# A change to a kernel

A Trainium2 kernel in raw Bass. Each change is traced through the code before it is run; then its result is given, and at the end why.

## The inputs

From the reference program:

~~~python
kernel_name = 'mk_conv_preact_d4_conv_nchw256_3a5a90'
~~~

The reference program's inputs, by name, type and shape:

~~~text
x: float32 [2, 256, 56, 56]
L0_conv_qkv_w: float32 [768, 256]
L0_conv_qkv_b: float32 [768]
L0_conv_proj_w: float32 [256, 256]
L0_conv_proj_b: float32 [256]
L0_conv_relative_bias: float32 [169, 8]
L1_conv_kernel: float32 [4, 4]
L2_conv_cfc: float32 [256, 2]
L2_conv_theta_w: float32 [128, 256]
L2_conv_theta_b: float32 [128]
L2_conv_phi_w: float32 [128, 256]
L2_conv_phi_b: float32 [128]
L2_conv_g_w: float32 [128, 256]
L2_conv_g_b: float32 [128]
L2_conv_out_w: float32 [256, 128]
L2_conv_out_b: float32 [256]
L3_conv_Wq: float32 [128, 256]
L3_conv_Wk: float32 [128, 256]
L3_conv_Wv: float32 [128, 256]
L3_conv_Wo: float32 [256, 128]
L3_conv_base_w: float32 [1, 1]
L3_conv_spline_w: float32 [1, 1, 8]
L3_conv_spline_scaler: float32 [1, 1]
~~~

## The kernel

This version passes the check below. Parts that the changes do not touch are left out, as marked.

~~~python
from contextlib import ExitStack, contextmanager
import numpy as np
import concourse.bass as bass
from concourse import mybir
F32 = mybir.dt.float32
ALU = mybir.AluOpType
ACT = mybir.ActivationFunctionType
AX = mybir.AxisListType
P = 128
B = 2
HALVES = 2
UNITS = B * HALVES
IMG = 56
L = IMG * IMG
CHUNK = 8 * IMG
CHUNKS = L // CHUNK
# ... lines 17 to 22 left out
TILE = 2 * IMG
TILES = L // TILE
# ... lines 25 to 37 left out
BIAS_ROW = (WS * WIN + 6 * WIN) * HEADS0
CORNER_PIX = (0, 48 * IMG + 1, 7 * IMG + 6, 55 * IMG + 7)
HEADS3 = 4
HD3 = 32
QT3 = 64
TILES3 = L // QT3
HALF = L // 2
SUB = HALF // 4
KNOT_H = 2.4
KNOT_IN, KNOT_OUT = 1.2, 3.6
W_QKV, W_PROJ, W_THETA, W_PHI, W_G, W_OUT, W_Q3, W_K3, W_V3, W_O3, W_BLOCKS = \
# ... lines 49 to 86 left out
def signals(nc, tag):
    with ExitStack() as st:
        made = []
        def make(name):
            made.append(st.enter_context(nc.semaphore(f"{name}_{tag}")))
# ... lines 92 to 95 left out
            def _(sp):
                for s in made:
                    sp.sem_clear(s)
class OnChip:
    pass
def conv_preact_kernel(nc, x, qkv_w, qkv_b, proj_w, proj_b, rel_bias, fir, cfc, theta_w, theta_b,
                       phi_w, phi_b, g_w, g_b, out_w, out_b, wq3, wk3, wv3, wo3, base_w, spline_w,
                       spline_scaler, mask_dram, spline_m, out):
    with ExitStack() as ctx:
        def sb(name, shape):
            return ctx.enter_context(nc.sbuf_tensor(name, shape, F32))
        m = OnChip()
        m.X = sb("X", [P, UNITS, L])
        m.WT = sb("WT", [P, W_BLOCKS, P])
        m.ident = sb("ident", [P, P])
# ... lines 111 to 139 left out
def load_and_turn(nc, m, a):
    with ExitStack() as st:
        sem = st.enter_context(signals(nc, "load"))
        wnat = st.enter_context(nc.sbuf_tensor("wnat", [P, W_BLOCKS, P], F32))
        turned = [st.enter_context(nc.psum_tensor(f"turned{i}", [P, 4, P], F32)) for i in range(2)]
# ... lines 145 to 196 left out
            def _(pe):
                pe.wait_ge(tables_made, 5)
                pe.wait_ge(w_loaded, 160)
                for n in range(W_BLOCKS // 4):
                    if n >= 2:
                        pe.wait_ge(w_copied, n - 1)
                    for j in range(4):
                        t = pe.transpose(turned[n % 2][:, j, :], wnat[:, 4 * n + j, :], m.ident[:, :])
                    t.then_inc(w_turned, 1)
            @block.vector
            def _(dve):
                for n in range(W_BLOCKS // 4):
                    dve.wait_ge(w_turned, n + 1)
                    dve.tensor_copy(m.WT[:, 4 * n:4 * n + 4, :], turned[n % 2][:, :, :]).then_inc(w_copied, 1)
                dve.wait_ge(w_copied, W_BLOCKS // 4)
def group_norm_stats(nc, m, tag):
    with ExitStack() as st:
        sem = st.enter_context(signals(nc, tag))
        sb = lambda name, shape: st.enter_context(nc.sbuf_tensor(name + tag, shape, F32))
# ... lines 216 to 224 left out
        chain, moments, grouped, var_ready, std_ready = (sem(n) for n in ("gn_chain", "gn_moments", "gn_grouped", "gn_var", "gn_std"))
# ... lines 226 to 229 left out
                def link(ins):
                    done[0] += 1
                    ins.then_inc(chain, 1)
# ... lines 233 to 257 left out
            def _(pe):
                pe.wait_ge(moments, 2)
                pe.matmul(gp[:, :], m.group[:, :], e2[:, :, :].rearrange("p u s -> p (u s)"), start=True, stop=True).then_inc(grouped, 1)
            @block.scalar
            def _(act):
                act.wait_ge(var_ready, 1)
                act.activation(gstd[:, :], geps[:, :], ACT.Sqrt).then_inc(std_ready, 1)
                act.wait_ge(std_ready, 1)
def bias_rows0(nc, m, bias_dram):
    with ExitStack() as st:
        sem = st.enter_context(signals(nc, "bias"))
        rows = [st.enter_context(nc.sbuf_tensor(f"bias_rows{k}", [P, BIAS_ROW], F32)) for k in range(2)]
# ... lines 270 to 274 left out
            def _(pool):
                pool.memset(m.onehot[:, :], 0.0).then_inc(table, 1)
                pool.wait_ge(table, 1)
                pool.affine_select(out=m.onehot[:, :], in_=m.onehot[:, :], compare_op=ALU.not_equal, fill=1.0, base=-ONEHOT_OFF,
                                   pattern=[[1, ONEHOT_W]], channel_multiplier=-1).then_inc(table, 1)
# ... lines 280 to 296 left out
            def _(dve):
                for k, (u0, nu) in enumerate(blocks):
                    dve.wait_ge(laid_out, k + 1)
                    dve.tensor_copy(rows[k][0:nu, :], rp[k][0:nu, 0:BIAS_ROW]).then_inc(copied, 1)
            @block.sync
            def _(sp):
                for k, (u0, nu) in enumerate(blocks):
                    sp.wait_ge(copied, k + 1)
                    sp.dma_start(bias_dram[u0:u0 + nu, :], rows[k][0:nu, :]).then_inc(stored, 16)
                sp.wait_ge(stored, 32)
def attention0(nc, m, b, mask_dram, bias_dram):
    scale = float(HD0) ** -0.5
    with ExitStack() as outer:
        keep = lambda name, shape: outer.enter_context(nc.sbuf_tensor(f"{name}_{b}", shape, F32))
# ... lines 311 to 320 left out
        sem = st.enter_context(signals(nc, f"p0_{b}"))
# ... lines 322 to 325 left out
            def _(dve):
                for i in range(HALVES):
                    u = HALVES * b + i
                    dve.tensor_scalar(xn[:, i, :], m.X[:, u, :], m.rstd[:, u:u + 1], m.nbias[:, u:u + 1], ALU.mult, ALU.add).then_inc(normed, 1)
                dve.tensor_scalar(qb[:, :], m.qkvb[:, 0:2], scale, None, ALU.mult).then_inc(qb_ready, 1)
                dve.memset(O[:, :, :], 0.0).then_inc(cleared, 1)
            @block.gpsimd
            def _(pool):
                pool.memset(Q[:, :, GRID * GRID:PAIR0 + 6], 0.0).then_inc(cleared, 1)
                pool.memset(Q[:, :, CORNER0 - 6:CORNER0], 0.0).then_inc(cleared, 1)
            @block.tensor
            def _(pe):
                pe.wait_ge(normed, HALVES)
                for n in range(HALVES * CHUNKS):
                    k, o = n // HALVES, n % HALVES
                    if n >= 4:
                        pe.wait_ge(q_placed, n - 3)
                    for i in range(HALVES):
                        mm = pe.matmul(qp[n % 4][:, :, :].rearrange("p r c -> p (r c)"), m.WT[:, W_QKV + 2 * o + i, :],
                                       xn[:, i, CHUNK * k:CHUNK * (k + 1)], start=(i == 0), stop=(i == HALVES - 1))
                    mm.then_inc(q_made, 1)
# ... lines 347 to 373 left out
def row_pairs0(nc, m, b, xn, Q, O, mask_dram, bias_dram):
    with ExitStack() as st:
        sem = st.enter_context(signals(nc, f"a0_{b}"))
        sb = lambda name, shape: st.enter_context(nc.sbuf_tensor(f"{name}_{b}", shape, F32))
        ps = lambda name, shape: st.enter_context(nc.psum_tensor(f"{name}_{b}", shape, F32))
# ... lines 379 to 382 left out
        rows = [sb(f"rows{r}", [TILE, BIAS_ROW]) for r in range(2)]
# ... lines 384 to 387 left out
        scp = ps("scp", [P, 4, 512])
# ... lines 389 to 408 left out
        with nc.Block() as block:
            @block.sync
            def _(sp):
                def load(eng, t, r, turn):
                    eng.wait_ge(masked, t + 1)
                    eng.dma_start(mask[r][:, :], mask_dram[bass.ds(t, 1)].rearrange("t p c -> p (t c)")).then_inc(tables_loaded[r], 16)
                    eng.wait_ge(bias_ready, t + 1)
                    for q in range(2):
                        eng.dma_start(rows[r][q * IMG:(q + 1) * IMG, :], bias_dram[bass.ds(2 * t + GRID * q, IMG), :]).then_inc(tables_loaded[r], 16)
                ramp(sp, load, nothing)
# ... lines 419 to 455 left out
            def _(pe):
                def front(eng, t, r, turn):
# ... lines 458 to 470 left out
                    for f in range(HALVES):
                        for h in range(4):
                            rows = slice(HD0 * h, HD0 * (h + 1))
                            mm = eng.matmul(scp[0:TILE, h, f * COLS:(f + 1) * COLS], kt[r][rows, f, :], qt[r][rows, f, :], start=True, stop=True)
                    mm.then_inc(scores_made, 1)
                def back(eng, t, r, turn):
                    eng.wait_ge(masked, t + 3)
                    eng.wait_ge(o_added, HALVES * (t + 1))
                    for f in range(HALVES):
                        for h in range(4):
                            rows = slice(HD0 * h, HD0 * (h + 1))
# ... lines 482 to 509 left out
def border0(nc, m, b, xn, Q, O):
    with ExitStack() as st:
        sem = st.enter_context(signals(nc, f"a0_{b}"))
        sb = lambda name, shape: st.enter_context(nc.sbuf_tensor(f"{name}_{b}", shape, F32))
        ps = lambda name, shape: st.enter_context(nc.psum_tensor(f"{name}_{b}", shape, F32))
# ... lines 515 to 527 left out
        q_zeroed, eb_made, eb_ready, mask_made, xe_ready, qe_ready, kv_made, kv_ready, s_made, s_masked, a_ready, o_made, o_placed = (
# ... lines 529 to 532 left out
        with nc.Block() as block:
            @block.gpsimd
            def _(pool):
# ... lines 536 to 539 left out
                left, right = emask[:, :, 1, :], emask[:, :, 0, :]
# ... lines 541 to 545 left out
            def _(act):
                def group(eng, g, n, width, nq, xsrc, qat):
                    eng.activation(xe[:, :, 0:n * width].rearrange("p f (n w) -> p f n w", n=n), xsrc, ACT.Copy).then_inc(xe_ready, 1)
                    for h in range(4):
                        rows = slice(HD0 * h, HD0 * (h + 1))
# ... lines 551 to 561 left out
                for h in range(4):
                    rows = slice(HD0 * h, HD0 * (h + 1))
# ... lines 564 to 568 left out
            def _(pe):
# ... lines 570 to 579 left out
                def group(eng, g, n, width, nq, xe_count):
# ... lines 581 to 602 left out
                    for w in range(n):
                        for f in range(HALVES):
                            for h in range(4):
                                rows = slice(HD0 * h, HD0 * (h + 1))
# ... lines 607 to 646 left out
def project_out0(nc, m, b, O):
    with ExitStack() as st:
        sem = st.enter_context(signals(nc, f"p0_{b}"))
        yp = [st.enter_context(nc.psum_tensor(f"yp{i}_{b}", [P, 512], F32)) for i in range(8)]
        y_made, y_added = sem("y_made"), sem("y_added")
        slots = EXTRA + DX_STEP
        spans = [(500 * k, 500) for k in range(5)] + [(slots, 314), (PAIR0 + 6, 294), (CORNER0, 48)]
        with nc.Block() as block:
            @block.tensor
            def _(pe):
                for n in range(2 * len(spans)):
                    f, (at, w) = n % 2, spans[n // 2]
                    if n >= 8:
                        pe.wait_ge(y_added, n - 7)
                    for i in range(HALVES):
                        mm = pe.matmul(yp[n % 8][:, 0:w], m.WT[:, W_PROJ + 2 * f + i, :], O[:, i, at:at + w], start=(i == 0), stop=(i == 1))
                    mm.then_inc(y_made, 1)
            @block.vector
            def _(dve):
                for n in range(2 * len(spans)):
# ... lines 667 to 671 left out
                    def add(dst, src):
# ... lines 673 to 689 left out
def blur1(nc, m):
# ... lines 691 to 695 left out
    with ExitStack() as st:
        sem = st.enter_context(signals(nc, "blur"))
        pad = [st.enter_context(nc.sbuf_tensor(f"pad{r}", [P, W, W], F32)) for r in range(2)]
        diag = [st.enter_context(nc.sbuf_tensor(f"diag_tap{j}", [P, P], F32)) for j in range(TAPS_PE)]
        sums = [st.enter_context(nc.psum_tensor(f"tap_sums{k}", [P, 512], F32)) for k in range(CHUNKS)]
# ... lines 701 to 704 left out
            def _(pool):
                for r in range(2):
                    pool.memset(pad[r][:, :, :], 0.0).then_inc(cleared, 1)
            @block.scalar
            def _(act):
                for u in range(UNITS):
                    act.wait_ge(cleared, u % 2 + 1)
                    if u >= 2:
                        act.wait_ge(added, CHUNKS * (u - 1))
                    act.activation(pad[u % 2][:, PAD:PAD + IMG, PAD:PAD + IMG], m.X[:, u, :].rearrange("p (r c) -> p r c", c=IMG),
                                   ACT.Identity, bias=m.nbias[:, u:u + 1], scale=m.rstd[:, u:u + 1]).then_inc(padded, 1)
# ... lines 716 to 748 left out
def pipeline(eng, tiles, stages):
# ... lines 750 to 754 left out
    head = lags + lags % 2
# ... lines 756 to 763 left out
def attention2(nc, m):
    with ExitStack() as outer:
        keep = lambda name, shape: outer.enter_context(nc.sbuf_tensor(name, shape, F32))
# ... lines 767 to 778 left out
def channel_gate2(nc, m, gate_scale, gate_bias):
    with ExitStack() as st:
        sb = lambda name: st.enter_context(nc.sbuf_tensor(name, [P, UNITS], F32))
        mean, scaled, std, z, ez, r2, z0 = (sb("cg_" + n) for n in ("mean", "scaled", "std", "z", "ez", "r2", "z0"))
        sem = st.enter_context(signals(nc, "gate"))
        chain, var_ready, std_ready, z_ready, exp_ready = (sem(n) for n in ("chain", "var_ready", "std_ready", "z_ready", "exp_ready"))
# ... lines 785 to 788 left out
        with nc.Block() as block:
            @block.vector
            def _(dve):
                done = [0]
                def link(ins):
                    done[0] += 1
                    ins.then_inc(chain, 1)
                    dve.wait_ge(chain, done[0])
# ... lines 797 to 811 left out
            def _(act):
                act.wait_ge(var_ready, 1)
                act.activation(std[:, :], scaled[:, :], ACT.Sqrt).then_inc(std_ready, 1)
                act.wait_ge(z_ready, 1)
                act.activation(ez[:, :], z[:, :], ACT.Exp, scale=-1.0).then_inc(exp_ready, 1)
def project2(nc, m, b, s, theta, phi, gT, gate_scale, gate_bias):
    with ExitStack() as st:
        pp = [st.enter_context(nc.psum_tensor(f"pp{i}_{b}", [P, 512], F32)) for i in range(8)]
        sem = st.enter_context(signals(nc, f"p2_{b}"))
        gated, made, kept_a, kept_v = (sem(n) for n in ("gated", "made", "kept_a", "kept_v"))
# ... lines 822 to 824 left out
            def _(dve):
                for f in range(HALVES):
                    u = HALVES * b + f
                    dve.tensor_scalar(s[:, f, :], m.X[:, u, :], gate_scale[:, u:u + 1], gate_bias[:, u:u + 1], ALU.mult, ALU.add).then_inc(gated, 1)
                for k in range(CHUNKS):
                    dve.wait_ge(made, 3 * k + 3)
                    dve.tensor_tensor(gT[:, 4 * k:4 * k + 4, :], pp[(3 * k + 2) % 8][0:TILE, :].rearrange("p (j c) -> p j c", j=4),
                                      m.gbias[0:TILE, :].unsqueeze(1).to_broadcast([TILE, 4, P]), ALU.add).then_inc(kept_v, 1)
                dve.wait_ge(kept_v, CHUNKS)
            @block.scalar
            def _(act):
                for k in range(CHUNKS):
                    for j, dst in enumerate((theta, phi)):
                        act.wait_ge(made, 3 * k + j + 1)
                        act.activation(dst[:, CHUNK * k:CHUNK * (k + 1)], pp[(3 * k + j) % 8][:, 0:CHUNK], ACT.Identity, bias=m.bias2[:, j:j + 1]).then_inc(kept_a, 1)
                act.wait_ge(kept_a, 2 * CHUNKS)
# ... lines 841 to 863 left out
def softmax2(nc, m, b, theta, phi, gT, nl):
    SUB2 = L // 8
    with ExitStack() as st:
        sem = st.enter_context(signals(nc, f"a2_{b}"))
        sb = lambda name, shape: st.enter_context(nc.sbuf_tensor(f"a2_{name}_{b}", shape, F32))
        ps = lambda name, shape: st.enter_context(nc.psum_tensor(f"a2_{name}_{b}", shape, F32))
        q = [sb(f"q{r}", [P, TILE]) for r in range(2)]
        prob = [sb(f"prob{r}", [TILE, L]) for r in range(2)]
        probT = [sb(f"probT{r}", [TILE, 4, TILE]) for r in range(2)]
# ... lines 873 to 877 left out
        rinv = [sb(f"rinv{r}", [TILE, 1]) for r in range(2)]
        scp = [ps(f"scores{i}", [TILE, 2, 512]) for i in range(2)]
# ... lines 880 to 882 left out
        q_ready, s_made, s_copied, max_step, max_ready, exp_done, turned, copied_v, copied_a, pv_done, inv_ready, o_normed, o_turned, o_placed = (
            sem(n) for n in ("q_ready", "s_made", "s_copied", "max_step", "max_ready", "exp_done", "turned", "copied_v", "copied_a", "pv_done", "inv_ready", "o_normed", "o_turned", "o_placed"))
# ... lines 885 to 893 left out
        with nc.Block() as block:
            @block.gpsimd
            def _(pool):
                def stage_q(eng, t, r):
                    eng.wait_ge(s_made, 4 * (t + 1))
                    eng.tensor_copy(q[r][:, :], theta[:, bass.ds(TILE * t, TILE)]).then_inc(q_ready, 1)
                pipeline(pool, TILES, [(stage_q, 0)])
            @block.tensor
            def _(pe):
                def scores(eng, t, r):
                    eng.wait_ge(q_ready, t + 1)
                    for g in range(4):
                        eng.wait_ge(s_copied, 4 * t + g + 1)
                        for j in range(2):
                            at = SUB2 * (2 * g + j)
                            mm = eng.matmul(scp[g % 2][:, j, 0:SUB2], q[r][:, :], phi[:, at:at + SUB2], start=True, stop=True)
                        mm.then_inc(s_made, 1)
# ... lines 911 to 961 left out
            def _(act):
# ... lines 963 to 971 left out
                act.sem_inc(copied_a, 3)
                act.sem_inc(o_placed, 1)
                pipeline(act, TILES, [(copies, 1), (place_out, 2), (exponent, 0)])
                act.wait_ge(o_placed, TILES + 1)
def project_out2(nc, m, b, s, nl):
    with ExitStack() as st:
        yp = [st.enter_context(nc.psum_tensor(f"y2p{i}_{b}", [P, 512], F32)) for i in range(8)]
        sem = st.enter_context(signals(nc, f"y2_{b}"))
        made, added, with_s = (sem(n) for n in ("made", "added", "with_s"))
        with nc.Block() as block:
            @block.tensor
            def _(pe):
                for n in range(HALVES * CHUNKS):
                    f, k = n // CHUNKS, n % CHUNKS
                    if n >= 8:
                        pe.wait_ge(added, n - 7)
                    pe.matmul(yp[n % 8][:, 0:CHUNK], m.WT[:, W_OUT + f, :], nl[:, CHUNK * k:CHUNK * (k + 1)], start=True, stop=True).then_inc(made, 1)
            @block.vector
            def _(dve):
                for f in range(HALVES):
                    X = m.X[:, HALVES * b + f, :]
                    dve.tensor_tensor(X, X, s[:, f, :], ALU.add).then_inc(with_s, 1)
                for n in range(HALVES * CHUNKS):
                    f, k = n // CHUNKS, n % CHUNKS
                    dve.wait_ge(made, n + 1)
                    dve.wait_ge(with_s, f + 1)
                    X = m.X[:, HALVES * b + f, CHUNK * k:CHUNK * (k + 1)]
# ... lines 999 to 1004 stand in the diff
    lags = max(lag for _, lag in stages)
    def edge(k):
        for fn, lag in stages:
            if 0 <= k - lag < BLOCKS3:
                fn(eng, k - lag, (k - lag) % 2, (k - lag) // TILES3)
    head = lags + lags % 2
    turns = (TILES3 - head) // 2
    for p in range(PAIRS3):
        first = TILES3 * p
        for k in range(first, first + head):
            edge(k)
        with eng.Fori(0, turns) as i:
            for k in (first + head, first + head + 1):
                for fn, lag in stages:
                    fn(eng, 2 * i + (k - lag), (k - lag) % 2, p)
        for k in range(first + head + 2 * turns, first + TILES3):
            edge(k)
    for k in range(BLOCKS3, BLOCKS3 + lags):
        edge(k)
def attention3(nc, m, out):
    with ExitStack() as outer:
        keep = lambda name, shape: outer.enter_context(nc.sbuf_tensor(name, shape, F32))
        dram = lambda name, shape: nc.dram_tensor(name, shape, F32, kind="Internal").ap()
        k = OnChip()
        k.c = keep("spline_c", [P, 8])
# ... lines 1030 to 1039 stand in the diff
        kan_attention3(nc, m, k, out)
def spline_constants3(nc, m, k):
    c = k.c
    with ExitStack() as st:
# ... lines 1044 to 1050 stand in the diff
                done = [0]
                def link(ins):
                    done[0] += 1
                    ins.then_inc(chain, 1)
                    dve.wait_ge(chain, done[0])
                link(dve.tensor_scalar(scaled[:, :], m.coef[:, :], m.scaler[:, :], None, ALU.mult))
                link(dve.tensor_tensor(prod[:, :, :], m.smat[:, :, :], scaled[:, :].unsqueeze(1).to_broadcast([P, 8, 8]), ALU.mult))
# ... lines 1058 to 1083 stand in the diff
        JOBS = 3 * CHUNKS
# ... lines 1085 to 1091 stand in the diff
                for k in range(CHUNKS):
                    cols = slice(CHUNK * k, CHUNK * (k + 1))
                    sp.wait_ge(kept_a, 2 * k + 1)
                    sp.dma_start(k3.q_dram[b][:, cols], Q[:, cols]).then_inc(stored, 16)
                    sp.wait_ge(kept_a, 2 * k + 2)
                    sp.dma_start(k3.k_dram[b][:, cols], K[:, cols]).then_inc(stored, 16)
                    sp.wait_ge(kept_v, k + 1)
                    sp.dma_start(k3.v_dram[b][:, 4 * k:4 * k + 4, :], V[:, 4 * k:4 * k + 4, :, :].rearrange("p j h c -> p j (h c)")).then_inc(stored, 16)
                sp.wait_ge(stored, 16 * 3 * CHUNKS)
            @block.vector
            def _(dve):
                for f in range(HALVES):
                    u = HALVES * b + f
# ... lines 1105 to 1112 stand in the diff
                for k in range(CHUNKS):
                    for j, dst in enumerate((Q, K)):
                        act.wait_ge(made, 3 * k + j + 1)
                        act.activation(dst[:, CHUNK * k:CHUNK * (k + 1)], pp[(3 * k + j) % 8][:, 0:CHUNK], ACT.Copy, scale=(scale, 1.0)[j]).then_inc(kept_a, 1)
                act.wait_ge(kept_a, 2 * CHUNKS)
            @block.tensor
            def _(pe):
                pe.wait_ge(normed, HALVES)
                for n in range(JOBS):
                    k, j = n // 3, n % 3
                    if n >= 8:
                        kk, jj = (n - 8) // 3, (n - 8) % 3
                        if jj == 2:
                            pe.wait_ge(kept_v, kk + 1)
                        else:
                            pe.wait_ge(kept_a, 2 * kk + jj + 1)
                    bank = pp[n % 8]
                    if j < 2:
                        for i in range(HALVES):
                            mm = pe.matmul(bank[:, 0:CHUNK], m.WT[:, (W_Q3, W_K3)[j] + i, :], xn[:, i, CHUNK * k:CHUNK * (k + 1)],
                                           start=(i == 0), stop=(i == 1))
                    else:
                        for q in range(4):
                            at = TILE * (4 * k + q)
                            for i in range(HALVES):
                                mm = pe.matmul(bank[0:TILE, P * q:P * (q + 1)], xn[:, i, at:at + TILE], m.WT[:, W_V3 + i, :],
                                               start=(i == 0), stop=(i == 1))
                    mm.then_inc(made, 1)
def kan_attention3(nc, m, k3, out):
    QUART = L // 4
    c, half_base, linear, steps = k3.c, k3.half_base, k3.linear, k3.steps
    with ExitStack() as st:
        sem = st.enter_context(signals(nc, "a3"))
# ... lines 1146 to 1152 stand in the diff
        x = [sb(f"x{g}", [P, QUART]) for g in range(4)]
        a = sb("a", [P, QUART])
        v1 = [sb(f"v1{g}", [P, QUART]) for g in range(2)]
        v2 = [sb(f"v2{g}", [P, QUART]) for g in range(2)]
        s1 = [sb(f"s1{g}", [P, QUART]) for g in range(4)]
        s2 = [sb(f"s2{g}", [P, QUART]) for g in range(4)]
        inner = [sb(f"inner{g}", [P, QUART]) for g in range(2)]
# ... lines 1160 to 1179 stand in the diff
            @block.sync
            def _(sp):
                def load_pair(p):
                    bb, pair = p // 2, p % 2
# ... lines 1184 to 1190 stand in the diff
                stores = 0
                for T in range(BLOCKS3):
                    p, t = T // TILES3, T % TILES3
                    bb, pair = p // 2, p % 2
                    if T >= 2:
                        sp.wait_ge(s_made, 4 * (T - 2) + 12)
                    for j in range(2):
                        sp.dma_start(q[T % 2][VW * j:VW * (j + 1), :], k3.q_dram[bb][VW * pair:VW * (pair + 1), QT3 * t:QT3 * (t + 1)]).then_inc(q_ready, 16)
                    if T == 0:
                        load_pair(0)
                    sp.wait_ge(q_ready, 32 * (T + 1))
                    if t == 6 and p + 1 < PAIRS3:
                        sp.wait_ge(loaded, 48 * (p + 1))
                        if p >= 1:
                            sp.wait_ge(s_made, 4 * TILES3 * p + 8)
                            sp.wait_ge(weighed, 7 * TILES3 * p + 2)
                        load_pair(p + 1)
                    if T == 2 * TILES3 + 8:
                        sp.wait_ge(x_added, 2 * TILES3 + 4)
                        store(0, slice(0, L))
                        stores += HALVES
                    if p == 3 and t % 7 == 6 and t > 6:
                        c = t // 7 - 1
                        sp.wait_ge(x_added, 3 * TILES3 + 7 * (c + 1) + 4)
                        store(1, slice(CHUNK * c, CHUNK * (c + 1)))
                        stores += HALVES
                sp.wait_ge(x_added, BLOCKS3 + 4)
                store(1, slice(CHUNK * (CHUNKS - 1), L))
                stores += HALVES
                sp.wait_ge(loaded, 48 * PAIRS3)
# ... lines 1221 to 1230 stand in the diff
                        eng.wait_ge(clipped, 2 * n + 4)
                        eng.wait_ge(with_tanh, n + 2)
                        eng.sem_inc(waits_met_p, 1)
                        eng.tensor_scalar(inner[g % 2][:, :], x[g][:, :], c[:, 0:1], c[:, 1:2], ALU.mult, ALU.add).then_inc(line_made, 1)
                    return stage
                def square(g):
                    def stage(eng, t, r, p):
                        z = inner[g % 2][:, :]
                        eng.wait_ge(line_made, 4 * t + g + 1)
                        eng.tensor_tensor(z, z, x[g][:, :], ALU.mult).then_inc(inner_made, 1)
                    return stage
                def cube(g, j):
                    def stage(eng, t, r, p):
                        n, s, v = 4 * t + g, (s1, s2)[j][g][:, :], (v1, v2)[j][g % 2][:, :]
# ... lines 1245 to 1258 stand in the diff
            def _(pe):
                def scores(g):
                    def stage(eng, t, r, p):
                        if g == 0:
                            eng.wait_ge(q_ready, 32 * t + 32)
                            eng.wait_ge(loaded, 48 * p + 48)
                        eng.wait_ge(clipped, 8 * t + 2 * g + 2)
                        eng.wait_ge(with_tanh, 4 * t + g + 1)
                        for j in range(2):
                            for h in range(2):
                                rows = slice(VW * j + HD3 * h, VW * j + HD3 * (h + 1))
                                mm = eng.matmul(scp[QT3 * h:QT3 * (h + 1), j, 0:SUB], q[r][rows, :], K[p % 2][rows, g, :], start=True, stop=True)
                        mm.then_inc(s_made, 1)
                    return stage
                def right_side(g):
                    def stage(eng, t, r, p):
                        n = 4 * t + g
                        eng.wait_ge(right_gated, n + 1)
                        if g == 0:
                            eng.wait_ge(x_added, t + 1)
                        for i, cubes in enumerate((s1, s2)):
                            eng.wait_ge(cubed, 2 * n + i + 5)
                            for j in range(2):
                                mm = eng.matmul(up[:, j, 0:SUB], steps[i][:, :], cubes[g][:, SUB * j:SUB * (j + 1)], start=(i == 0), stop=(i == 1))
                        mm.then_inc(right_made, 1)
                    return stage
                def turn(ch):
                    last = min(4 * TILE * (ch + 1) - 1, L - 1) // QUART
                    def stage(eng, t, r, p):
                        eng.wait_ge(exp_done, 4 * t + last + 9)
                        eng.wait_ge(copied, 7 * t + ch + 1)
                        for j in range(4):
                            at = TILE * (4 * ch + j)
                            mm = eng.transpose(tp[:, j, :], prob[r][:, at:at + TILE], m.ident[:, :])
                        mm.then_inc(turned, 1)
                    return stage
# ... lines 1295 to 1323 stand in the diff
                def gate(g):
                    def stage(eng, t, r, p):
                        eng.wait_ge(right_made, 4 * t + g + 5)
                        eng.wait_ge(turned, 7 * t + min(2 * g + 2, 7))
                        eng.scalar_tensor_tensor(banked(part(r, g)), banked(x[g][:, :]), 0.0, U, ALU.is_gt, ALU.mult).then_inc(right_gated, 1)
                    return stage
                def clip(g, j):
                    def stage(eng, t, r, p):
                        if j == 0:
                            eng.wait_ge(s_made, 4 * t + g + 9)
                        eng.tensor_scalar(x[g][:, SUB * j:SUB * (j + 1)], scp[:, j, 0:SUB], 6.0, -6.0, ALU.min, ALU.max).then_inc(clipped, 1)
                    return stage
                def add_tanh(g):
# ... lines 1337 to 1342 stand in the diff
                    return stage
                def times_x(g):
                    def stage(eng, t, r, p):
                        n = 4 * t + g
                        eng.wait_ge(with_tanh, n + 4)
                        eng.scalar_tensor_tensor(F, F, linear[:, :], banked(x[g][:, :]), ALU.add, ALU.mult).then_inc(based, 1)
                    return stage
                def left(g, j):
                    def stage(eng, t, r, p):
                        n = 4 * t + g
                        eng.wait_ge(cubed, 2 * n + j + 5)
                        if j == 0:
                            eng.wait_ge(based, n + 1)
                        else:
                            eng.wait_ge(left_added, 2 * n + 9)
                        eng.scalar_tensor_tensor(F, banked((s1, s2)[j][g][:, :]), c[:, 3 + j:4 + j], F, ALU.mult, ALU.add).then_inc(left_added, 1)
                    return stage
                def add_right(g):
                    def stage(eng, t, r, p):
                        n = 4 * t + g
                        eng.wait_ge(right_gated, n + 2)
                        eng.wait_ge(left_added, 2 * n + 10)
                        f = banked(part(r, g))
                        eng.sem_inc(waits_met_v, 1)
                        eng.tensor_tensor_reduce(out=f, in0=F, in1=f, scale=1.0, scalar=-3.0e38, op0=ALU.add, op1=ALU.max,
# ... lines 1368 to 1379 stand in the diff
                    eng.wait_ge(max_found, t + 1)
                    eng.wait_ge(exp_done, 4 * t + 4)
                    eng.tensor_scalar(nmax[r][:, :], rmax[r][:, :], -1.0, None, ALU.mult).then_inc(max_ready, 1)
                dve.sem_inc(clipped, 2)
                dve.sem_inc(with_tanh, 3)
                dve.sem_inc(left_added, 8)
                dve.sem_inc(right_gated, 1)
                dve.sem_inc(all_added, 1)
                dve.sem_inc(x_added, 4)
# ... lines 1389 to 1395 stand in the diff
                    if g == 2:
                        order.append((row_max, 1))
                pipeline_pairs(dve, order)
            @block.scalar
            def _(act):
                def tanh(g):
                    def stage(eng, t, r, p):
                        n = 4 * t + g
                        eng.wait_ge(clipped, 2 * n + 8 if not isinstance(t, int) else min(2 * n + 8, 8 * BLOCKS3 + 2))
                        if isinstance(t, int) and n + 3 > 4 * BLOCKS3:
                            eng.wait_ge(with_tanh, n + 3)
                        eng.activation(S, banked(x[g][:, :]), ACT.Tanh, scale=0.5).then_inc(tanh_made, 1)
                    return stage
                def magnitude(g):
                    def stage(eng, t, r, p):
                        n = 4 * t + g
                        eng.wait_ge(clipped, 2 * n + 4)
                        eng.wait_ge(v_ready, 3 * n + 3)
                        eng.activation(a[:, :], x[g][:, :], ACT.Abs).then_inc(v_ready, 1)
                    return stage
                def beyond(g, j):
                    def stage(eng, t, r, p):
                        n = 4 * t + g
                        eng.wait_ge(v_ready, 3 * n + 4)
                        eng.wait_ge(cubed, 2 * n + 1 + j)
                        eng.activation((v1, v2)[j][g % 2][:, :], a[:, :], ACT.Relu, bias=(-KNOT_IN, -KNOT_OUT)[j]).then_inc(v_ready, 1)
                    return stage
                def squared(g, j):
                    def stage(eng, t, r, p):
                        n = 4 * t + g
                        eng.wait_ge(v_ready, 3 * n + 5 + j)
                        eng.wait_ge(left_added, 2 * n + 1 + j)
                        eng.wait_ge(right_made, n + 1)
                        eng.activation((s1, s2)[j][g][:, :], (v1, v2)[j][g % 2][:, :], ACT.Square).then_inc(s_ready, 1)
                    return stage
                def copies(ch):
                    def stage(eng, t, r, p):
                        eng.wait_ge(turned, 7 * t + ch + 15)
                        eng.wait_ge(weighed, 7 * t + ch + 1)
# ... lines 1435 to 1445 stand in the diff
                        eng.activation(part(r, g), part(r, g), ACT.Exp, bias=nmax[r][:, :]).then_inc(exp_done, 1)
                    return stage
                act.sem_inc(v_ready, 3)
# ... lines 1449 to 1459 stand in the diff
        "L2_conv_cfc", "L2_conv_theta_w", "L2_conv_theta_b", "L2_conv_phi_w", "L2_conv_phi_b", "L2_conv_g_w", "L2_conv_g_b",
        "L2_conv_out_w", "L2_conv_out_b", "L3_conv_Wq", "L3_conv_Wk", "L3_conv_Wv", "L3_conv_Wo", "L3_conv_base_w",
        "L3_conv_spline_w", "L3_conv_spline_scaler"]
def kernel(**inputs):
# ... lines 1464 to 1470 left out
    for name, value in values:
        a = _np.ascontiguousarray(value)
        arrays[f"in_{name}_dram"] = a
        args.append(nc.dram_tensor(f"in_{name}_dram", a.shape, _mybir.dt.from_np(a.dtype), kind="ExternalInput").ap())
    args.append(nc.dram_tensor("out_0_dram", (B, HALVES * P, IMG, IMG), F32, kind="ExternalOutput").ap())
# ... lines 1476 to 1478 left out
~~~

## The check

Each version is built for the chip and then run in the instruction-level simulator with its race detector on. The run must end, and the outputs must be finite and agree with the reference within bounds. A version can fail by a data race, a semaphore race, a deadlock, NaN or inf, wrong values, a read of memory that it has not written, or a refusal by the build. The simulator fills memory that was never written with NaN and refuses most reads of bytes that still belong to an earlier tile.

## Change 1, to the kernel above

~~~diff
--- before.py
+++ after.py
@@ -999,6 +999,7 @@
                     dve.scalar_tensor_tensor(X, yp[n % 8][:, 0:CHUNK], m.bias2[:, 2 + f:3 + f], X, ALU.add, ALU.add).then_inc(added, 1)
                 dve.wait_ge(added, HALVES * CHUNKS)
 VW = 2 * HD3
+V1 = VW + 1
 PAIRS3 = 2 * B
 BLOCKS3 = PAIRS3 * TILES3
 def pipeline_pairs(eng, stages):
@@ -1030,10 +1031,10 @@
         k.half_base = keep("half_base", [P, 1])
         k.linear = keep("linear", [P, 1])
         k.steps = [keep(f"diag_d{j + 1}", [P, P]) for j in range(2)]
-        k.wo = keep("wo_by_pair", [P, 2, HALVES, P])
+        k.fold = keep("fold_heads", [P, QT3])
         k.q_dram = [dram(f"q3_dram{b}", (P, L)) for b in range(B)]
         k.k_dram = [dram(f"k3_dram{b}", (P, L)) for b in range(B)]
-        k.v_dram = [dram(f"v3_dram{b}", (TILE, TILES, HEADS3 * VW)) for b in range(B)]
+        k.v_dram = [dram(f"v3_dram{b}", (TILE, TILES, 2 * V1)) for b in range(B)]
         spline_constants3(nc, m, k)
         for b in range(B):
             project3(nc, m, b, k)
@@ -1044,7 +1045,7 @@
         prod = st.enter_context(nc.sbuf_tensor("sc_prod", [P, 8, 8], F32))
         scaled = st.enter_context(nc.sbuf_tensor("sc_scaled", [P, 8], F32))
         sem = st.enter_context(signals(nc, "sc"))
-        chain, wo_zeroed, wo_placed = sem("chain"), sem("wo_zeroed"), sem("wo_placed")
+        chain = sem("chain")
         with nc.Block() as block:
             @block.vector
             def _(dve):
@@ -1058,26 +1059,16 @@
                 link(dve.tensor_reduce(c[:, :], prod[:, :, :], AX.X, ALU.add))
                 link(dve.tensor_scalar(k.half_base[:, :], m.basew[:, :], 0.5, None, ALU.mult))
                 link(dve.tensor_tensor(k.linear[:, :], c[:, 2:3], k.half_base[:, :], ALU.add))
+                link(dve.tensor_tensor(k.fold[:, :], m.ident[:, 0:QT3], m.ident[:, QT3:2 * QT3], ALU.add))
                 for j in range(2):
                     link(dve.tensor_scalar(k.steps[j][:, :], m.ident[:, :], c[:, 5 + j:6 + j], None, ALU.mult))
-            @block.gpsimd
-            def _(pool):
-                pool.memset(k.wo[:, :, :, :], 0.0).then_inc(wo_zeroed, 1)
-            @block.sync
-            def _(sp):
-                sp.wait_ge(wo_zeroed, 1)
-                for pair in range(2):
-                    for h in range(2):
-                        head = 2 * pair + h
-                        sp.dma_start(k.wo[VW * h:VW * h + HD3, pair, :, :], m.WT[HD3 * head:HD3 * (head + 1), W_O3:W_O3 + HALVES, :]).then_inc(wo_placed, 16)
-                sp.wait_ge(wo_placed, 64)
 def project3(nc, m, b, k3):
     scale = 1.0 / float(np.sqrt(HD3))
     with ExitStack() as st:
         sb = lambda name, shape: st.enter_context(nc.sbuf_tensor(f"{name}_{b}", shape, F32))
         xn = sb("xn3", [P, HALVES, L])
         Q, K = sb("Q3", [P, L]), sb("K3", [P, L])
-        V = sb("V3", [TILE, TILES, HEADS3, VW])
+        V = sb("V3", [TILE, TILES, 2, V1])
         pp = [st.enter_context(nc.psum_tensor(f"p3p{i}_{b}", [P, 512], F32)) for i in range(8)]
         sem = st.enter_context(signals(nc, f"p3_{b}"))
         normed, made, kept_a, kept_v, ones_set, stored = (sem(n) for n in ("normed", "made", "kept_a", "kept_v", "ones_set", "stored"))
@@ -1085,7 +1076,7 @@
         with nc.Block() as block:
             @block.gpsimd
             def _(pool):
-                pool.memset(V[:, :, :, HD3:VW], 1.0).then_inc(ones_set, 1)
+                pool.memset(V[:, :, :, VW:V1], 1.0).then_inc(ones_set, 1)
             @block.sync
             def _(sp):
                 sp.wait_ge(ones_set, 1)
@@ -1105,8 +1096,8 @@
                     dve.tensor_scalar(xn[:, f, :], m.X[:, u, :], m.rstd[:, u:u + 1], m.nbias[:, u:u + 1], ALU.mult, ALU.add).then_inc(normed, 1)
                 for k in range(CHUNKS):
                     dve.wait_ge(made, 3 * k + 3)
-                    dve.tensor_copy(V[:, 4 * k:4 * k + 4, :, 0:HD3],
-                                    pp[(3 * k + 2) % 8][0:TILE, :].rearrange("p (j h c) -> p j h c", j=4, h=HEADS3)).then_inc(kept_v, 1)
+                    dve.tensor_copy(V[:, 4 * k:4 * k + 4, :, 0:VW],
+                                    pp[(3 * k + 2) % 8][0:TILE, :].rearrange("p (j h c) -> p j h c", j=4, h=2)).then_inc(kept_v, 1)
                 dve.wait_ge(kept_v, CHUNKS)
             @block.scalar
             def _(act):
@@ -1146,7 +1137,7 @@
         sb = lambda name, shape: st.enter_context(nc.sbuf_tensor(f"a3_{name}", shape, F32))
         ps = lambda name, shape: st.enter_context(nc.psum_tensor(f"a3_{name}", shape, F32))
         K = [sb(f"K{r}", [P, 4, SUB]) for r in range(2)]
-        V = [sb(f"V{r}", [TILE, TILES, 2, VW]) for r in range(2)]
+        V = [sb(f"V{r}", [TILE, TILES, V1]) for r in range(2)]
         q = [sb(f"q{r}", [P, QT3]) for r in range(2)]
         prob = [sb(f"prob{r}", [P, L]) for r in range(2)]
         probT = [sb(f"probT{r}", [TILE, 4, P]) for r in range(2)]
@@ -1160,20 +1151,22 @@
         gmax = [sb(f"gmax{r}", [P, 4]) for r in range(2)]
         rmax = [sb(f"rmax{r}", [P, 1]) for r in range(2)]
         nmax = [sb(f"nmax{r}", [P, 1]) for r in range(2)]
-        raw, sums = sb("raw", [P, QT3]), sb("sums", [P, QT3])
-        o = [sb(f"o{r}", [P, QT3]) for r in range(2)]
+        rinv = sb("rinv", [P, 1])
+        by_query = sb("by_query", [P, VW])
+        o = sb("o", [P, QT3])
         scp = ps("scores", [P, 2, 512])
         up = ps("right_sides", [P, 2, 512])
         fp = ps("kan", [P, 2, 512])
         tp = ps("turned", [TILE, 4, P])
-        op = ps("weighed", [P, 512])
+        op = ps("weighed", [P, V1])
         yp = up[:, :, SUB:SUB + QT3]
+        folded = scp[:, 0, SUB:SUB + QT3]
         S, U, F = scp[:, :, 0:SUB], up[:, :, 0:SUB], fp[:, :, 0:SUB]
         banked = lambda ap: ap.rearrange("p (j c) -> p j c", j=2)
         part = lambda r, g: prob[r][:, QUART * g:QUART * (g + 1)]
-        (loaded, q_ready, inverted, divided, y_made, x_added, out_stored, margin_set, s_made, clipped, v_ready, s_ready, cubed, line_made, inner_made, tanh_made, with_tanh, based, left_added,
+        (loaded, q_ready, inverted, heads_folded, o_ready, y_made, x_added, out_stored, margin_set, s_made, clipped, v_ready, s_ready, cubed, line_made, inner_made, tanh_made, with_tanh, based, left_added,
          right_made, right_gated, all_added, max_found, max_ready, exp_done, turned, copied, weighed, placed, waits_met_v, waits_met_p) = (
-            sem(n) for n in ("loaded", "q_ready", "inverted", "divided", "y_made", "x_added", "out_stored", "margin_set", "s_made", "clipped", "v_ready", "s_ready", "cubed", "line_made", "inner_made",
+            sem(n) for n in ("loaded", "q_ready", "inverted", "heads_folded", "o_ready", "y_made", "x_added", "out_stored", "margin_set", "s_made", "clipped", "v_ready", "s_ready", "cubed", "line_made", "inner_made",
                              "tanh_made", "with_tanh", "based", "left_added", "right_made", "right_gated", "all_added", "max_found",
                              "max_ready", "exp_done", "turned", "copied", "weighed", "placed", "waits_met_v", "waits_met_p"))
         with nc.Block() as block:
@@ -1184,7 +1177,7 @@
                     rows = k3.k_dram[bb][VW * pair:VW * (pair + 1), :].rearrange("p (g j c) -> p g j c", g=4, j=2)
                     for j in range(2):
                         sp.dma_start(K[p % 2][VW * j:VW * (j + 1), :, :], rows[:, :, j, :]).then_inc(loaded, 16)
-                    sp.dma_start(V[p % 2][:, :, :, :].rearrange("p j h c -> p j (h c)"), k3.v_dram[bb][:, :, 2 * VW * pair:2 * VW * (pair + 1)]).then_inc(loaded, 16)
+                    sp.dma_start(V[p % 2][:, :, :], k3.v_dram[bb][:, :, V1 * pair:V1 * (pair + 1)]).then_inc(loaded, 16)
                 def store(bb, cols):
                     for f in range(HALVES):
                         sp.dma_start(out[bb, f * P:(f + 1) * P].rearrange("c h w -> c (h w)")[:, cols], m.X[:, HALVES * bb + f, cols]).then_inc(out_stored, 16)
@@ -1221,10 +1214,6 @@
                 sp.wait_ge(out_stored, 16 * stores)
             @block.gpsimd
             def _(pool):
-                def divide(eng, t, r, p):
-                    eng.wait_ge(inverted, t + 1)
-                    eng.wait_ge(y_made, t + 1)
-                    eng.tensor_tensor(o[r][:, :], raw[:, :], sums[:, :], ALU.mult).then_inc(divided, 1)
                 def line(g):
                     def stage(eng, t, r, p):
                         n = 4 * t + g
@@ -1245,14 +1234,11 @@
                         eng.wait_ge(s_ready, 2 * n + j + 1)
                         eng.tensor_tensor(s, s, v, ALU.mult).then_inc(cubed, 1)
                     return stage
-                pool.memset(sums[:, :], 1.0).then_inc(margin_set, 1)
+                pool.memset(by_query[:, :], 0.0).then_inc(margin_set, 1)
                 pool.sem_inc(cubed, 4)
-                pool.sem_inc(divided, 1)
                 order = []
                 for g in range(4):
                     (g1, l1), (g2, l2) = (((g - back) % 4, int(g < back)) for back in (1, 2))
-                    if g == 3:
-                        order.append((divide, 3))
                     order += [(line(g2), l2), (cube(g2, 1), l2), (square(g2), l2), (cube(g1, 0), l1)]
                 pipeline_pairs(pool, order)
             @block.tensor
@@ -1295,29 +1281,35 @@
                 def weigh(ch):
                     def stage(eng, t, r, p):
                         if ch == 0:
-                            eng.wait_ge(placed, 3 * t + 3)
+                            eng.wait_ge(placed, 2 * t + 2)
                         eng.wait_ge(copied, 7 * t + ch + 2)
                         for j in range(4):
                             k = 4 * ch + j
-                            for h in range(2):
-                                mm = eng.matmul(op[VW * h:VW * (h + 1), 0:QT3], V[p % 2][:, k, h, :], probT[(r + ch) % 2][:, j, QT3 * h:QT3 * (h + 1)],
-                                                start=(k == 0), stop=(k == TILES - 1))
+                            mm = eng.matmul(op[:, :], probT[(r + ch) % 2][:, j, :], V[p % 2][:, k, :], start=(k == 0), stop=(k == TILES - 1))
                         mm.then_inc(weighed, 1)
                     return stage
                 def project_out(eng, t, r, p):
-                    eng.wait_ge(divided, t + 2)
+                    eng.wait_ge(o_ready, t + 4)
                     eng.wait_ge(right_gated, 4 * t + 16 if not isinstance(t, int) else min(4 * t + 16, 4 * BLOCKS3 + 1))
+                    rows = slice(VW * (p % 2), VW * (p % 2 + 1))
                     for f in range(HALVES):
-                        mm = eng.matmul(yp[:, f, :], k3.wo[:, p % 2, f, :], o[r][:, :], start=True, stop=True)
+                        mm = eng.matmul(yp[:, f, :], m.WT[rows, W_O3 + f, :], o[rows, :], start=True, stop=True)
                     mm.then_inc(y_made, 1)
+                def fold_heads(eng, t, r, p):
+                    rows = slice(VW * (p % 2), VW * (p % 2 + 1))
+                    eng.wait_ge(placed, 2 * t + 4)
+                    eng.wait_ge(clipped, 8 * t + 30 if not isinstance(t, int) else min(8 * t + 30, 8 * BLOCKS3 + 2))
+                    eng.wait_ge(with_tanh, 4 * t + 15 if not isinstance(t, int) else min(4 * t + 15, 4 * BLOCKS3 + 3))
+                    eng.matmul(folded[rows, :], by_query[:, :], k3.fold[:, :], start=True, stop=True).then_inc(heads_folded, 1)
                 pe.sem_inc(s_made, 8)
-                pe.sem_inc(y_made, 2)
+                pe.sem_inc(y_made, 1)
+                pe.sem_inc(heads_folded, 1)
                 pe.sem_inc(right_made, 4)
                 pe.sem_inc(turned, 14)
                 pe.sem_inc(weighed, 2)
                 pipeline_pairs(pe, [(scores(0), 0), (right_side(2), 1), (weigh(5), 3), (weigh(6), 3), (turn(0), 2),
                                       (scores(1), 0), (project_out, 4), (right_side(3), 1), (turn(1), 2), (weigh(0), 2), (turn(2), 2),
-                                      (scores(2), 0), (right_side(0), 0), (weigh(1), 2), (turn(3), 2), (weigh(2), 2), (turn(4), 2),
+                                      (fold_heads, 3), (scores(2), 0), (right_side(0), 0), (weigh(1), 2), (turn(3), 2), (weigh(2), 2), (turn(4), 2),
                                       (scores(3), 0), (right_side(1), 0), (weigh(3), 2), (turn(5), 2), (weigh(4), 2), (turn(6), 2)])
             @block.vector
             def _(dve):
@@ -1337,6 +1329,8 @@
                     def stage(eng, t, r, p):
                         n = 4 * t + g
                         eng.wait_ge(all_added, n + 1)
+                        if g == 0:
+                            eng.wait_ge(o_ready, t + 1)
                         eng.wait_ge(tanh_made, n + 1)
                         eng.wait_ge(inner_made, n + 1)
                         eng.scalar_tensor_tensor(F, S, half_base[:, :], banked(inner[g % 2][:, :]), ALU.mult, ALU.add).then_inc(with_tanh, 1)
@@ -1368,12 +1362,12 @@
                                                  accum_out=gmax[r][:, g:g + 1]).then_inc(all_added, 1)
                     return stage
                 def add_output(eng, t, r, p):
-                    eng.wait_ge(y_made, t + 3)
+                    eng.wait_ge(y_made, t + 2)
                     X = m.X[:, HALVES * (p // 2):HALVES * (p // 2 + 1), bass.ds(QT3 * (t - TILES3 * p), QT3)]
                     eng.tensor_tensor(X, X, yp, ALU.add).then_inc(x_added, 1)
                 def invert(eng, t, r, p):
-                    eng.wait_ge(placed, 3 * t + 6)
-                    eng.reciprocal(sums[:, :], sums[:, :]).then_inc(inverted, 1)
+                    eng.wait_ge(weighed, 7 * t + 9)
+                    eng.reciprocal(rinv[:, :], op[:, VW:V1]).then_inc(inverted, 1)
                 def row_max(eng, t, r, p):
                     eng.wait_ge(all_added, 4 * t + 5)
                     eng.tensor_reduce(rmax[r][:, :], gmax[r][:, :], AX.X, ALU.max).then_inc(max_found, 1)
@@ -1389,7 +1383,7 @@
                 order = []
                 for g in range(4):
                     (g2, l2), (g3, l3) = (((g - back) % 4, int(g < back)) for back in (2, 3))
-                    order += [(add_tanh(g3), l3)] + [(invert, 3)] * (g == 2) + [(times_x(g3), l3), (left(g3, 0), l3), (clip(g, 0), 0), (left(g3, 1), l3),
+                    order += [(add_tanh(g3), l3)] + [(invert, 3)] * (g == 1) + [(times_x(g3), l3), (left(g3, 0), l3), (clip(g, 0), 0), (left(g3, 1), l3),
                               (clip(g, 1), 0), (add_right(g3), l3), (gate(g2), l2)]
                     if g == 1:
                         order.append((add_output, 4))
@@ -1435,11 +1429,16 @@
                         eng.copy(probT[(r + ch) % 2][:, :, :], tp[:, :, :]).then_inc(copied, 1)
                     return stage
                 def place(eng, t, r, p):
-                    eng.wait_ge(weighed, 7 * t + 9)
-                    eng.wait_ge(divided, t + 1)
-                    eng.copy(raw[:, :], op[:, 0:QT3]).then_inc(placed, 1)
+                    eng.wait_ge(inverted, t + 1)
+                    eng.wait_ge(heads_folded, t + 1)
                     for h in range(2):
-                        eng.copy(sums[VW * h:VW * h + HD3, :], op[VW * h + HD3:VW * (h + 1), 0:QT3]).then_inc(placed, 1)
+                        rows, cols = slice(QT3 * h, QT3 * (h + 1)), slice(HD3 * h, HD3 * (h + 1))
+                        eng.activation(by_query[rows, cols], op[rows, cols], ACT.Copy, scale=rinv[rows, :]).then_inc(placed, 1)
+                def keep_o(eng, t, r, p):
+                    rows = slice(VW * (p % 2), VW * (p % 2 + 1))
+                    eng.wait_ge(heads_folded, t + 2)
+                    eng.wait_ge(y_made, t + 1)
+                    eng.copy(o[rows, :], folded[rows, :]).then_inc(o_ready, 1)
                 def exponent(g):
                     def stage(eng, t, r, p):
                         eng.wait_ge(max_ready, t + 1)
@@ -1449,11 +1448,12 @@
                 act.sem_inc(exp_done, 8)
                 act.sem_inc(copied, 1)
                 act.wait_ge(margin_set, 1)
-                act.sem_inc(placed, 3)
+                act.sem_inc(placed, 2)
+                act.sem_inc(o_ready, 3)
                 order = []
                 for g, early, e, late in ((0, (copies(0), 2), (exponent(1), 2), (place, 3)), (1, (copies(1), 2), (exponent(2), 2), (copies(2), 2)),
                                           (2, (copies(3), 2), (exponent(3), 2), (copies(4), 2)), (3, (copies(5), 2), (exponent(0), 1), (copies(6), 2))):
-                    order += [(tanh((g - 2) % 4), int(g < 2)), (magnitude(g), 0), early, (beyond(g, 0), 0), e, (beyond(g, 1), 0),
+                    order += [(tanh((g - 2) % 4), int(g < 2))] + [(keep_o, 3)] * (g == 2) + [(magnitude(g), 0), early, (beyond(g, 0), 0), e, (beyond(g, 1), 0),
                               (squared(g, 0), 0), late, (squared(g, 1), 0)]
                 pipeline_pairs(act, order)
 _INS = ["x", "L0_conv_qkv_w", "L0_conv_qkv_b", "L0_conv_proj_w", "L0_conv_proj_b", "L0_conv_relative_bias", "L1_conv_kernel",
~~~

### Trace

1. The diff in order.
 - `V1 = VW + 1` = 65.
 - `k.wo` [P,2,2,P] goes and `k.fold` [P,64] comes. `v_dram` rows shrink to 130.
 - `spline_constants3` loses the `wo_zeroed`/`wo_placed` blocks and gains a linked add for `fold`.
 - `project3`: V becomes [112,28,2,65], with the ones in column 64.
 - `kan_attention3` SBUF: V [112,28,65]; `rinv`, `by_query` and a single `o` replace `raw`, `sums` and `o[2]`.
 - PSUM: `op` is [P,65], and `folded` is columns 392:456 of scp bank 0.
 - Semaphores: `divided` goes; `heads_folded` and `o_ready` come.
 - Pool: `divide` is removed.
 - PE: `weigh` has swapped operands, `project_out` reads `m.WT`, and `fold_heads` is new.
 - DVE: `add_tanh` gains a wait for g=0, and `invert` moves to g=1 and reads PSUM.
 - ACT: `place` is rewritten and `keep_o` is new.

2. Shapes. The PSUM view `(j h c)` with j=4, h=2 gives c=64, matching `0:VW`. The DMA of `V[...]` as `(h c)` is 130 wide, matching `2 * V1`. The pair load takes 65 columns at `V1 * pair`: 64 channels and one ones column. The SP store waits for `ones_set` and `kept_v`, so all 130 columns are written first.

3. Is the algebra right? `weigh` computes probT[112,128].T @ V[112,65] into op[128,65]. Row 64h+query holds both heads' channels plus the row's sum in column 64. `place` keeps rows 64h..64h+63 and columns 32h..32h+31, scaled by `rinv`. The other half of `by_query` stays zero from the memset, and ACT waits for `margin_set` before it starts. `fold` has a 1 at p=q and at p=64+q, so `by_query`.T @ `fold` gives [channel, query], 64 by 64. `project_out` contracts it with WT rows 64*(p%2), the rows the old DMA took as `HD3 * head`. The values agree.

4. Operand rules. Partition starts are 0 and 64 everywhere. `folded` ends at 456 of 512 floats. PSUM holds scp 2, up 2, fp 2, tp 1 and op 1, which is 8 banks, and op comes after the full-bank tp. SBUF use falls. `reciprocal` reads PSUM on VectorE and `by_query` goes from PSUM to SBUF on ScalarE; both are allowed. `scale=rinv[rows, :]` is a per-partition pointer. The Trainium skill allows pointer scales but does not say whether `Copy` is special for them. No printed line refuses it.

5. Removed waits. `divide` waited on `inverted` and `y_made`; `raw` and `sums` are gone with it. The `wo` DMA wait guarded only `k.wo`. WT was finished in `load_and_turn`. The `fold` add is chained by `link`.

6. op and rinv. `weighed` starts at 2, so `invert(t)` at 7t+9 sees all seven weighs of t. `place(t)` waits `inverted` t+1, so ACT and DVE do not meet in op. `weigh(0)` of t+1 waits `placed` 2(t+1)+2 = 2t+4, which is 2 initial plus 2(t+1) places. For t=0 the wait is 2, met by the initial increments. `invert(t+1)` needs weighs that waited for `place(t)`, so rinv is free too.

7. by_query. `place(t)` waits `heads_folded` t+1, which is 1 initial plus t folds, so fold(t-1) has read it. `fold_heads(t)` waits `placed` 2t+4, both halves of t.

8. Does `folded` collide in scp bank 0? At tick k=t+3 the fold stands after scores(1), n=4k+1. Its `clipped` wait 8t+30 = 8k+6 = 2+2(4k+2) means clip(4k+1) is done. Its `with_tanh` wait 4t+15 = 4k+3 means add_tanh(4k-1) is done. Tanh(4k) waits for 8k+8, the clip of scores(4k+2), which PE issues after the fold. So the fold runs with the bank idle.

9. Does anything destroy or race `folded` before `keep_o`? Scores(4k+2) writes columns 0:392 of each bank. Its start flag clears bits, not data, so 392:456 survive. `keep_o(k-3)` follows tanh(4k) on ACT, and tanh(4k) waited for clip(4k+2), so PE and DVE are out of the bank. The next DVE use is add_tanh(4k). Its new wait is `o_ready` k+1, and 3 initial plus k-2 copies is k+1. Scores(4k+3) waits `with_tanh` 4k+4, which follows that add. The bank is handed over in turn. Tick 3: add_tanh(12) waits 4, met by keep_o(0). Ticks 0 to 2 wait 1, 2, 3, met at once.

10. The tail, where scores and adds cease. BLOCKS3=196. Fold(193) at tick 196 waits min(1574,1570)=1570 and min(787,787)=787, the final totals. Fold(194) at tick 197 could overwrite what keep_o(193) reads, since no add_tanh separates them. However, PE first passes `project_out(193)`, which waits `o_ready` 197 = 3+194, so keep_o(193) is done. Fold(195) is covered the same way.

11. The single `o`. keep_o(t) waits `y_made` t+1; 1 initial plus t projections means project_out(t-1) has read it. project_out(t) waits `o_ready` t+4. `add_output(t)` waits `y_made` t+2, which matches. Across t=48/49 the rows change from 0:64 to 64:128, with p taken from the same t in both stages.

12. Deadlock in a middle tick k? ACT place(k-3) needs invert on DVE at g=1. Before that DVE needs tanh(4k-2), which is the first ACT stage of the tick; clip(4k); and gate(4k-2), whose right side uses cubes fed by squares of tick k-1. Of ACT, PE needs only stages of tick k-1 to reach weigh(5) and weigh(6). Nothing there needs ACT past `place`. weigh(0) then waits for place, and its copies(0) precedes place. The fold needs add_tanh(4k-1), which scores(4k+2) already needed. That add needs tanh(4k-1) at ACT g=1, after place, and add_output(k-4), which needs project_out ahead of the fold. keep_o needs clip(4k+2), which stands on DVE before the waiting add_tanh(4k). No cycle appears.

13. Row tiles. `project_out` now contracts 64 rows into the up banks beside 128-row right sides. Its two matmuls share one row tile and use two banks, and a 128-row matmul shares those rows. Where p changes, as at t=48/49, two `project_out` calls write the same banks from disjoint row tiles, but project_out(t) waits `o_ready` t+4 and keep_o(t) waits `y_made` t+1, so project_out(t-1) is done. The fold (128 rows) before scores (32 rows) overlaps rows likewise.

14. Counters at the end. The last value of each of these semaphores is awaited: `inverted` by place, `placed` by fold, `heads_folded` by keep_o, `o_ready` by project_out, `y_made` by add_output. Each is incremented from a single engine.

15. Weighing: no fault was found. The riskiest new access is `keep_o` reading scp bank 0 between scores. It is closed by `eng.wait_ge(o_ready, t + 1)` in `add_tanh` and, in the tail, by `eng.wait_ge(o_ready, t + 4)` in `project_out`. The remaining doubt is builder treatment of a `Copy` with a pointer scale. The forecast is a pass.

Verdict before the run: it passes the check (chance of passing: 86 in 100).

### Result

The version failed with a data race.

~~~text
PsumBankConflict: PSUM bank conflict (core 0): PE WRITE(a3_right_sides) and the earlier DVE READ(a3_right_sides) both use PSUM bank 2, partitions 0-31, and nothing orders them: the earlier instruction is DVE instruction #9350 and engine PE is only synchronized with DVE instructions through #9349.
Prior Instruction I-16752 : DVE TensorTensor wait:S[y_made_a3]>=195 out=[dt.float32@X_set+9216:[[12544, 128], [3136, 2], [1, 64]]] in=[dt.float32@X_set+9216:[[12544, 128], [3136, 2], [1, 64]], dt.float32@a3_right_sides_set+392:[[1024, 128], [512, 2], [1, 64]]] op=AluOpType.add  update:S[x_added_a3]++1
Current Instruction I-13155 :  PE Matmult wait:S[right_gated_a3]>=785 out=[dt.float32@a3_right_sides_set+392:[[1024, 128], [1, 64]]] in=[dt.float32@a3_o_set+4096:[[64, 64], [1, 64]], dt.float32@WT_set+265984:[[4096, 64], [1, 128]]] start_tensor_calc=True stop_tensor_calc=True tile_size=(64, 128) tile_position=(64, 0) 
~~~

## Trying a fix

PE's `project_out(194)` writes `yp` in PSUM bank 2 while DVE's `add_output(193)` may still read it; the DVE wait `y_made` 195 = t + 2 gives t = 193. PE's wait 785 is the cap `4 * BLOCKS3 + 1`, reached at `gate(783)` in tick 196, but `add_output(193)` stands in tick 197. PE's other path to DVE is `o_ready`, `heads_folded`, `placed`, `inverted`, which ends at `invert(194)` in tick 197. The change moved `invert` from `g == 2`, after `add_output`, to `g == 1`, before it, so PE knows DVE only through #9349. `project_out(195)` has the same gap; for t = 193, the fold's `with_tanh` 787 still covers `add_output(192)`. The repair must order `add_output(t-1)` before `project_out(t)`. `x_added` is 4 + t then. A direct wait leaves the new place of `invert` alone.

~~~diff
--- before.py
+++ after.py
@@ -1291,4 +1291,5 @@
                 def project_out(eng, t, r, p):
                     eng.wait_ge(o_ready, t + 4)
+                    eng.wait_ge(x_added, t + 4)
                     eng.wait_ge(right_gated, 4 * t + 16 if not isinstance(t, int) else min(4 * t + 16, 4 * BLOCKS3 + 1))
                     rows = slice(VW * (p % 2), VW * (p % 2 + 1))
~~~

`x_added` starts at 4 and gains one per `add_output`, so t + 4 counts the add of t - 1 in every tick, 194 and 195 included; t = 0 passes at once. Earlier ticks already had this order through `right_gated`, and that add needs only `project_out(t-1)`, so no cycle arises. No space is added, and DVE alone increments the semaphore. The remaining risk is a separate fault in the left-out lines or one hidden behind this tail conflict. Chance of passing: 88 in 100.

The patched version passed the check.

The run confirms that `x_added` t + 4 removes the conflict and that no second fault shows; the patched version was not run on a chip. The patch cures the fault and gives up only the unsafe overlap of t = 194 and 195. The forecast's "already had this order through `right_gated`" holds up to t = 192; for t = 193 the order came from `with_tanh` 787. Its "needs only `project_out(t-1)`" leaves out DVE's queue: `add_output(t-1)` also stands behind `invert(t)`, which waits for the weighs of t. PE issues those before `project_out(t)`, so there is still no cycle. Queuing `invert` behind `add_output` would be another place, untested.

## Why change 1 failed

The deciding rule, which the message applies and the Trainium skill's page "PSUM — Partial Sum Buffer" states, is that PE and DVE accesses to one bank and quadrant must be ordered. Before the change, `divided` t + 2 implied `inverted` t + 1, and `invert(t)` followed `add_output(t-1)` on DVE. A chip would be exposed too: the skill reports `PSUM_COLLISION` and wrong reads, and the bytes themselves may be overwritten early (not run).

The trace in hindsight. Step 11 went wrong. It checked "`add_output(t)` waits `y_made` t+2, which matches", the read after the write, and never asked what keeps `project_out(t)` off `yp` until `add_output(t-1)` has read it. Step 10 ran the tail for `folded` but not for `yp`. Step 5 listed the waits of `divide` but missed what passed through them to `project_out`.

The printed list `[(invert, 3)] * (g == 1)`, followed by `order.append((add_output, 4))`, shows the reversal. The cap `min(4 * t + 16, 4 * BLOCKS3 + 1)` shows that the other guard stops advancing. Step 15's "no fault was found" falls with this; the patched version passed with that one order added.

To carry over. When a stage is moved within an engine's order, list the consumers that relied on it to imply an earlier stage had finished. Recheck each buffer's write-after-read in the tail, where waits capped with `min` stop advancing.
